# A change to a kernel

A Trainium2 kernel in Tile for eight cores. Each change is traced through the code before it is run; then its result is given, and at the end why.

## The reference

~~~python
import numpy as np
import jax
import jax.numpy as jnp
def _softmax(x, axis=-1):
    return jax.nn.softmax(x, axis=axis)
def _gelu(x):
    return jax.nn.gelu(x, approximate=True)
def _silu(x):
    return jax.nn.silu(x)
def _sigmoid(x):
    return jax.nn.sigmoid(x)
def _layernorm(x, axis=-1, eps=1e-05):
    m = jnp.mean(x, axis=axis, keepdims=True)
    v = jnp.var(x, axis=axis, keepdims=True)
    return (x - m) / jnp.sqrt(v + eps)
def _scatter_add(tgt, idx, src, axis=0):
    return tgt.at[idx].add(src)
def _segment_sum(src, seg, n):
    return jax.ops.segment_sum(src, seg, n)
kernel_name = 'mk_seq_preln_d1_jaxref_r8_780300'
def setup_float32(seed: int=0):
    np.random.seed(seed)
    _w = jnp.asarray
    def _L0_attn_setup():
        import jax, jax.numpy as jnp
        import numpy as np
        NUM_HEADS = 16
        def _l2_normalize_complex(z):
            n = jnp.sqrt(jnp.sum(jnp.abs(z) ** 2, axis=-1, keepdims=True))
            return z / n
        key = jax.random.key(0)
        k1, k2, k3, k4 = jax.random.split(key, 4)
        B, S, D = (4, 512, 256)
        scale = 1.0 / np.sqrt(D)
        return {'x': jax.random.normal(k1, (B, S, D), dtype=jnp.float32), 'W_q': jax.random.normal(k2, (D, D), dtype=jnp.float32) * scale, 'W_kv': jax.random.normal(k3, (D, D), dtype=jnp.float32) * scale, 'W_o': jax.random.normal(k4, (D, D), dtype=jnp.float32) * scale}
    _L0_attn_in = _L0_attn_setup()
    def _L0_ffn_setup():
        import jax, jax.numpy as jnp
        import numpy as np
        B_, S, D = (2, 256, 256)
        F_ = 1024
        R = 16
        H = 16
        HD = D // H
        MOD_SCALE = 0.1
        EPS = 1e-06
        def _rmsnorm(x, w):
            v = jnp.mean(x * x, axis=-1, keepdims=True)
            return x * jax.lax.rsqrt(v + EPS) * w
        def _attention(x, Wq, Wk, Wv, Wo):
            b, s, d = x.shape
            q = (x @ Wq.T).reshape(b, s, H, HD)
            k = (x @ Wk.T).reshape(b, s, H, HD)
            v = (x @ Wv.T).reshape(b, s, H, HD)
            scores = jnp.einsum('bqhd,bkhd->bhqk', q, k) / np.sqrt(HD).astype(np.float32)
            causal = jnp.tril(jnp.ones((s, s), bool))
            scores = jnp.where(causal, scores, jnp.finfo(scores.dtype).min)
            probs = jax.nn.softmax(scores, axis=-1)
            out = jnp.einsum('bhqk,bkhd->bqhd', probs, v).reshape(b, s, d)
            return out @ Wo.T
        key = jax.random.key(0)
        ks = jax.random.split(key, 12)
        sd = 0.02
        return {'hidden_states': jax.random.normal(ks[0], (B_, S, D), jnp.float32), 'ln1_w': jnp.ones((D,), jnp.float32), 'ln2_w': jnp.ones((D,), jnp.float32), 'Wq': jax.random.normal(ks[1], (D, D), jnp.float32) * sd, 'Wk': jax.random.normal(ks[2], (D, D), jnp.float32) * sd, 'Wv': jax.random.normal(ks[3], (D, D), jnp.float32) * sd, 'Wo': jax.random.normal(ks[4], (D, D), jnp.float32) * sd, 'A': jax.random.normal(ks[5], (D, R), jnp.float32) * (0.01 / np.sqrt(D)), 'B': jax.random.normal(ks[6], (R, F_), jnp.float32) * (0.01 / np.sqrt(R)), 'W_in_base': jax.random.normal(ks[7], (F_, D), jnp.float32) * sd, 'W_up_base': jax.random.normal(ks[8], (F_, D), jnp.float32) * sd, 'W_down': jax.random.normal(ks[9], (D, F_), jnp.float32) * sd}
    _L0_ffn_in = _L0_ffn_setup()
    _d = {'L0_attn_x': _L0_attn_in['x'], 'L0_attn_W_q': _L0_attn_in['W_q'], 'L0_attn_W_kv': _L0_attn_in['W_kv'], 'L0_attn_W_o': _L0_attn_in['W_o'], 'L0_ffn_ln1_w': _L0_ffn_in['ln1_w'], 'L0_ffn_ln2_w': _L0_ffn_in['ln2_w'], 'L0_ffn_Wq': _L0_ffn_in['Wq'], 'L0_ffn_Wk': _L0_ffn_in['Wk'], 'L0_ffn_Wv': _L0_ffn_in['Wv'], 'L0_ffn_Wo': _L0_ffn_in['Wo'], 'L0_ffn_A': _L0_ffn_in['A'], 'L0_ffn_B': _L0_ffn_in['B'], 'L0_ffn_W_in_base': _L0_ffn_in['W_in_base'], 'L0_ffn_W_up_base': _L0_ffn_in['W_up_base'], 'L0_ffn_W_down': _L0_ffn_in['W_down']}
    _x0 = _d['L0_attn_x']
    _d['L0_attn_x'] = jax.random.normal(jax.random.fold_in(jax.random.key(0), 1), (1, 1024, 256), dtype=_x0.dtype)
    del _x0
    return _d
def reference_float32(L0_attn_x, L0_attn_W_q, L0_attn_W_kv, L0_attn_W_o, L0_ffn_ln1_w, L0_ffn_ln2_w, L0_ffn_Wq, L0_ffn_Wk, L0_ffn_Wv, L0_ffn_Wo, L0_ffn_A, L0_ffn_B, L0_ffn_W_in_base, L0_ffn_W_up_base, L0_ffn_W_down):
    def _L0_attn_ref(x, W_q, W_kv, W_o):
        import jax, jax.numpy as jnp
        import numpy as np
        NUM_HEADS = 16
        def _l2_normalize_complex(z):
            n = jnp.sqrt(jnp.sum(jnp.abs(z) ** 2, axis=-1, keepdims=True))
            return z / n
        B, S, D = x.shape
        H = NUM_HEADS
        hd = D // H
        q = (x @ W_q.T).reshape(B, S, H, hd)
        kv = (x @ W_kv.T).reshape(B, S, H, hd)
        qf = jnp.fft.fft(q, axis=-1)
        kvf = jnp.fft.fft(kv, axis=-1)
        qf = _l2_normalize_complex(qf)
        kvf = _l2_normalize_complex(kvf)
        kvf = jnp.cumsum(kvf, axis=1)
        qv = qf * kvf
        values_hat = jnp.fft.ifft(qv, axis=-1).real.astype(x.dtype)
        values_hat = values_hat.reshape(B, S, D)
        return values_hat @ W_o.T
    def _L0_ffn_ref(hidden_states, ln1_w, ln2_w, Wq, Wk, Wv, Wo, A, B, W_in_base, W_up_base, W_down):
        import jax, jax.numpy as jnp
        import numpy as np
        B_, S, D = (2, 256, 256)
        F_ = 1024
        R = 16
        H = 16
        HD = D // H
        MOD_SCALE = 0.1
        EPS = 1e-06
        def _rmsnorm(x, w):
            v = jnp.mean(x * x, axis=-1, keepdims=True)
            return x * jax.lax.rsqrt(v + EPS) * w
        def _attention(x, Wq, Wk, Wv, Wo):
            b, s, d = x.shape
            q = (x @ Wq.T).reshape(b, s, H, HD)
            k = (x @ Wk.T).reshape(b, s, H, HD)
            v = (x @ Wv.T).reshape(b, s, H, HD)
            scores = jnp.einsum('bqhd,bkhd->bhqk', q, k) / np.sqrt(HD).astype(np.float32)
            causal = jnp.tril(jnp.ones((s, s), bool))
            scores = jnp.where(causal, scores, jnp.finfo(scores.dtype).min)
            probs = jax.nn.softmax(scores, axis=-1)
            out = jnp.einsum('bhqk,bkhd->bqhd', probs, v).reshape(b, s, d)
            return out @ Wo.T
        residual = hidden_states
        x = _rmsnorm(hidden_states, ln1_w)
        attn = _attention(x, Wq, Wk, Wv, Wo)
        mod = MOD_SCALE * jnp.tanh(attn @ A)
        h = _rmsnorm(residual, ln2_w)
        gate_pre = h @ W_in_base.T + mod * (h @ A) @ B
        gate = jax.nn.silu(gate_pre)
        up = h @ W_up_base.T
        mlp_out = gate * up @ W_down.T
        return residual + mlp_out
    x = L0_attn_x
    x = x + _L0_attn_ref(_layernorm(x, axis=-1), L0_attn_W_q, L0_attn_W_kv, L0_attn_W_o)
    x = x + _L0_ffn_ref(_layernorm(x, axis=-1), L0_ffn_ln1_w, L0_ffn_ln2_w, L0_ffn_Wq, L0_ffn_Wk, L0_ffn_Wv, L0_ffn_Wo, L0_ffn_A, L0_ffn_B, L0_ffn_W_in_base, L0_ffn_W_up_base, L0_ffn_W_down)
    return x
_drawn_inputs = setup_float32
def setup_float32(seed=0):
    import zlib
    import numpy as np
    out = dict(_drawn_inputs(seed))
    spreads = {'L0_ffn_ln1_w': (1.0, 0.6), 'L0_ffn_ln2_w': (1.0, 0.6)}
    factors = {'L0_ffn_Wq': 64.0,
     'L0_ffn_Wk': 64.0,
     'L0_ffn_Wv': 64.0,
     'L0_ffn_Wo': 64.0,
     'L0_ffn_A': 64.0,
     'L0_ffn_B': 64.0,
     'L0_ffn_W_in_base': 3.098,
     'L0_ffn_W_up_base': 3.048,
     'L0_ffn_W_down': 3.063}
    for name, (base, spread) in spreads.items():
        noise = np.random.default_rng([zlib.crc32(name.encode()), seed]).standard_normal(out[name].shape)
        drawn = base * np.exp(spread * noise) if base else spread * noise
        out[name] = jnp.asarray(drawn.astype(out[name].dtype))
    for name, factor in factors.items():
        out[name] = (out[name] * factor).astype(out[name].dtype)
    return out
def setup_inputs():
    return {k: jnp.asarray(v).astype(jnp.bfloat16) for k, v in setup_float32(0).items()}
def reference(**inputs):
    out = reference_float32(**{k: v.astype(jnp.float32) for k, v in inputs.items()})
    return jax.tree.map(lambda v: v.astype(jnp.bfloat16), out)
~~~

## The kernel

This version passes the check below.

~~~python
import numpy as np
import ml_dtypes
from concourse import mybir
import concourse.bass as bass
AF = mybir.ActivationFunctionType
AL = mybir.AluOpType
AX = mybir.AxisListType
BF = mybir.dt.bfloat16
F32 = mybir.dt.float32
EN = mybir.EngineType
NEG = -1.0e30
ONES2 = 1.0019378662109375
ALL8 = ("core_a", "core_b", "hbm")
def input_shard_spec():
    return {"L0_attn_x": (None, ALL8, None)}
def _constants():
    j = np.arange(8)
    d = np.arange(16)
    c = np.cos(2 * np.pi * np.outer(d, j) / 16)
    s = np.sin(2 * np.pi * np.outer(d, j) / 16)
    alt = (-1.0) ** d
    dre, dim = c / 4.0, -s / 4.0
    dim[:, 0] = alt / 4.0
    ga1, ga2, gb = c / 8.0, -c / 8.0, -s / 8.0
    ga1[:, 0] = 1.0 / 16
    ga2[:, 0] = alt / 16
    gb[:, 0] = 0.0
    e8 = np.eye(8)
    dft = np.concatenate([np.kron(e8, dre), np.kron(e8, dim)], 1)
    inv = np.concatenate([np.kron(e8, ga1), np.kron(e8, ga2), np.kron(e8, gb)], 1)
    w = np.array([1.0] + [2.0] * 7)
    ss = np.kron(np.eye(16), np.outer(w, np.ones(8)))
    ident = np.eye(128)
    i = np.arange(128)
    mask = np.where(i[None, :] <= i[:, None], 0.0, NEG)
    def halves(m):
        h = m.reshape(2, 64, 128).transpose(1, 0, 2).reshape(64, 256)
        return np.concatenate([h, h], 0)
    bdm = (i[:, None] // 16 == np.arange(8)[None, :]).astype(float)
    crit = np.concatenate([dft, ident, ss], 1)
    rest = np.concatenate([inv, halves(ident), halves(mask), bdm], 1)
    before = (np.arange(8)[None, :] < np.arange(8)[:, None]).astype(np.float32)
    before = np.ascontiguousarray(np.broadcast_to(before[:, None, :], (8, 128, 8)))
    return crit.astype(ml_dtypes.bfloat16), rest.astype(ml_dtypes.bfloat16), before
def kernel(tc, ins, outs):
    nc = tc.nc
    out = outs[0]
    crit_np, rest_np, before_np = _constants()
    crit_d = nc.inline_tensor(crit_np, name="c_crit")
    rest_d = nc.inline_tensor(rest_np, name="c_rest")
    before_d = nc.inline_tensor(before_np, name="c_before")
    groups = [list(range(8))]
    mm = nc.tensor.matmul
    with tc.sbuf_pool(name="sb", bufs=1) as sb, tc.psum_pool(name="ps", bufs=1) as ps:
        uid = [0]
        def psum(tag, shape, dt=F32):
            uid[0] += 1
            return ps.tile(shape, dt, name=f"{tag}{uid[0]}", tag=tag, bufs={"nat": 2, "st": 3, "o": 1}[tag])
        def act(o, i, func, **kw):
            nc.scalar.activation(out=o, in_=i, func=func, **kw)
        def evac(eng, o, i):
            if eng == "a":
                act(o, i, AF.Copy)
            else:
                nc.vector.tensor_copy(out=o, in_=i)
        def sbt(name, shape, dt=BF):
            return sb.tile(shape, dt, name=name)
        x_sb = sbt("x_sb", [128, 256])
        crit = sbt("crit", [128, 384])
        rest = sbt("rest", [128, 712])
        wq1 = sbt("wq1", [128, 2, 256])
        wkv1 = sbt("wkv1", [128, 2, 256])
        wo1 = sbt("wo1", [128, 2, 256])
        before = sbt("before", [128, 8], F32)
        lnw = sbt("lnw", [128, 4])
        lnf = sbt("lnf", [128, 4], F32)
        wqk = sbt("wqk", [128, 4, 256])
        wv = sbt("wv", [128, 2, 256])
        woa = sbt("woa", [128, 2, 256])
        amat = sbt("amat", [128, 2, 16])
        bmat = sbt("bmat", [16, 1024])
        win = sbt("win", [128, 8, 256])
        wup = sbt("wup", [128, 8, 256])
        wdn = sbt("wdn", [128, 2, 1024])
        tot_all = sbt("tot_all", [128, 8, 2], F32)
        qk = sbt("qk", [128, 2, 8, 128])
        vall = sbt("vall", [128, 8, 34])
        mod_all = sbt("mod_all", [128, 8, 16])
        out_all = sbt("out_all", [128, 8, 256])
        wz = sbt("wz", [128, 128])
        eps = sbt("eps", [128, 2], F32)
        ones = sbt("ones", [128, 128], F32)
        mxt = [sbt(f"mxt{i}", [128, 3, 128]) for i in range(2)]
        dft, ident, ssw = crit[:, 0:128], crit[:, 128:256], crit[:, 256:384]
        inv = rest[:, 0:192]
        idh = rest[:, 192:448].rearrange("p (a b) -> p a b", a=2)
        mkh = rest[:, 448:704].rearrange("p (a b) -> p a b", a=2)
        bdm = rest[:, 704:712]
        order = tc.manual_schedule(engines={EN.PE, EN.Activation, EN.DVE, EN.Pool, EN.SP})
        coll = tc.collective(
            replica_groups=groups,
            shared_outs=[tot_all[:], qk[:], vall[:], mod_all[:], out_all[:]],
            sems=5,
        )
        with order:
            nc.scalar.preload_act_table_set("natural_log_exp_and_others")
            nc.sync.dma_start(out=x_sb[:], in_=ins["L0_attn_x"][0, :, :])
            nc.sync.dma_start(out=crit[:], in_=crit_d[:, :])
            nc.sync.dma_start(out=wkv1[:], in_=ins["L0_attn_W_kv"][:, :].rearrange("(b p) i -> p b i", p=128))
            nc.sync.dma_start(out=wq1[:], in_=ins["L0_attn_W_q"][:, :].rearrange("(b p) i -> p b i", p=128))
            nc.sync.dma_start(out=wo1[:], in_=ins["L0_attn_W_o"][:, :].rearrange("(b p) i -> p b i", p=128))
            nc.sync.dma_start(out=rest[:], in_=rest_d[:, :])
            nc.vector.memset(wz[:].bitcast(F32), 0.0)
            nc.vector.memset(eps[:, 0:1], 1e-5)
            nc.vector.memset(eps[:, 1:2], 1e-11)
            nc.vector.memset(qk[:, 0].rearrange("p a b -> p (a b)").bitcast(F32), 0.0)
            nc.gpsimd.memset(qk[:, 1].rearrange("p a b -> p (a b)").bitcast(F32), ONES2)
            nc.gpsimd.memset(vall[:].rearrange("p a b -> p (a b)").bitcast(F32), ONES2)
            for t in mxt:
                nc.gpsimd.memset(t[:].rearrange("p a b -> p (a b)").bitcast(F32), 0.0)
            nc.vector.memset(ones[:], 1.0)
            for n, key in enumerate(("L0_ffn_Wq", "L0_ffn_Wk")):
                nc.sync.dma_start(out=wqk[:, 2 * n:2 * n + 2, :], in_=ins[key][:, :].rearrange("(b p) i -> p b i", p=128))
            nc.sync.dma_start(out=wv[:], in_=ins["L0_ffn_Wv"][:, :].rearrange("(b p) i -> p b i", p=128))
            nc.sync.dma_start(out=woa[:], in_=ins["L0_ffn_Wo"][:, :].rearrange("(b p) i -> p b i", p=128))
            pid = nc.sync.partition_id()
            nc.sync.dma_start(out=before[:], in_=before_d[bass.ds(pid, 1), :, :].rearrange("a p r -> (a p) r"))
            nc.gpsimd.dma_start(out=amat[:], in_=ins["L0_ffn_A"][:, :].rearrange("(b p) i -> p b i", p=128))
            with nc.allow_non_contiguous_dma(reason="small strided parameter loads"):
                nc.gpsimd.dma_start(out=lnw[:, 0:2], in_=ins["L0_ffn_ln1_w"][:].rearrange("(b p) -> p b", p=128))
                nc.gpsimd.dma_start(out=lnw[:, 2:4], in_=ins["L0_ffn_ln2_w"][:].rearrange("(b p) -> p b", p=128))
            src = ins["L0_ffn_W_in_base"][:, :].rearrange("(b p) i -> p b i", p=128)
            for h in range(4):
                nc.sync.dma_start(out=win[:, 2 * h:2 * h + 2, :], in_=src[:, 2 * h:2 * h + 2, :])
            nc.gpsimd.tensor_copy(out=lnf[:], in_=lnw[:])
            nc.gpsimd.dma_start(out=bmat[:], in_=ins["L0_ffn_B"][:, :])
        with coll as cc, tc.manual_schedule(engines={EN.PE, EN.Activation, EN.DVE, EN.Pool, EN.SP}):
            st6 = sbt("st6", [128, 6], F32)
            mv = sbt("mv", [128, 2], F32)
            rs = sbt("rs", [128, 1], F32)
            xl = sbt("xl", [128, 256])
            nc.vector.bn_stats(out=st6[:], in_=x_sb[:])
            nc.vector.bn_aggr(out=mv[:], in_=st6[:])
            act(rs[:], mv[:, 1:2], AF.Ln, bias=eps[:, 0:1])
            act(rs[:], rs[:], AF.Exp, scale=-0.5)
            nc.vector.tensor_scalar(out=xl[:], in0=x_sb[:], scalar1=mv[:, 0:1], scalar2=rs[:], op0=AL.subtract, op1=AL.mult)
            wf = sbt("wf", [128, 2, 2, 2, 128])
            xt = sbt("xt", [128, 2, 128])
            ob = psum("o", [128, 512])
            def warm(n, dst=None):
                d = psum("st", [128, 128])[:] if dst is None else dst
                for _ in range(n):
                    mm(d, lhsT=wz[:], rhs=wz[:], start=True, stop=True)
            def fold(n, w):
                for ib in range(2):
                    p = psum("st", [128, 2, 128])
                    for o in range(2):
                        mm(p[:, :, 64 * o:64 * o + 64], lhsT=w[:, o, ib * 128:(ib + 1) * 128],
                           rhs=dft.rearrange("p (c f) -> p c f", c=2), start=True, stop=True)
                    evac("ad"[ib], wf[:, n, ib], p[:])
            def spectra(n):
                p = psum("nat", [128, 2, 128])[:]
                for c in range(2):
                    for ib in range(2):
                        mm(p[:, c, :], lhsT=wf[:, n, ib, c, :], rhs=xt[:, ib, :], start=ib == 0, stop=ib == 1)
                sq = sbt(f"sq{n}", [128, 2, 128])
                act(sq[:], p, AF.Square)
                return p, sq
            def norms(n, sq):
                s_p = psum("st", [128, 128])
                for c in range(2):
                    mm(s_p[:], lhsT=ssw, rhs=sq[:, c], start=c == 0, stop=c == 1)
                r = sbt(f"rn{n}", [128, 128], F32)
                act(r[:], s_p[:], AF.Ln)
                act(r[:], r[:], AF.Exp, scale=-0.5)
                return r
            warm(22)
            fold(0, wkv1)
            warm(2)
            xt_p = psum("st", [128, 2, 128], BF)
            for b in range(2):
                nc.tensor.transpose(xt_p[:, b, :], xl[:, b * 128:(b + 1) * 128], ident)
            nc.vector.tensor_copy(out=xt[:], in_=xt_p[:])
            fold(1, wq1)
            spk, sqk = spectra(0)
            wot_p = psum("st", [128, 2, 256], BF)
            for o in range(2):
                for vb in range(2):
                    nc.tensor.transpose(wot_p[:, vb, o * 128:(o + 1) * 128], wo1[:, o, vb * 128:(vb + 1) * 128], ident)
            wot = sbt("wot", [128, 2, 256])
            nc.vector.tensor_copy(out=wot[:], in_=wot_p[:])
            rk = norms(0, sqk)
            spq, sqq = spectra(1)
            wof = sbt("wof", [128, 3, 256])
            def wofold(m):
                p = psum("st", [128, 256])
                for vb in range(2):
                    mm(p[64 * vb:64 * vb + 64, :], lhsT=inv[:, 64 * m:64 * m + 64], rhs=wot[:, vb, :], start=True, stop=True)
                return p
            w0 = wofold(0)
            kn = sbt("kn", [128, 2, 128], F32)
            tot = sbt("tot", [128, 2], F32)
            for c in range(2):
                nc.vector.tensor_tensor_reduce(out=kn[:, c, :], in0=spk[:, c, :], in1=rk[:], scale=1.0, scalar=0.0,
                                               op0=AL.mult, op1=AL.add, accum_out=tot[:, c:c + 1])
            cc.remote_dma_broadcast_einops(tot_all[:], tot[:], remote_sem=cc.sems[0], repeat="R p c -> S p R c")
            cc.wait_inc(cc.sems[0], 16, acquire=[tot_all[:]])
            rq = norms(1, sqq)
            nc.vector.memset(wup[0:1, 0, 0:1], 0.0)
            src = ins["L0_ffn_W_up_base"][:, :].rearrange("(b p) i -> p b i", p=128)
            for h in range(4):
                nc.sync.dma_start(out=wup[:, 2 * h:2 * h + 2, :], in_=src[:, 2 * h:2 * h + 2, :])
            src = ins["L0_ffn_W_down"][:, :].rearrange("(b p) i -> p b i", p=128)
            for b in range(2):
                for h in range(2):
                    nc.sync.dma_start(out=wdn[:, b, 512 * h:512 * h + 512], in_=src[:, b, 512 * h:512 * h + 512])
            act(wof[:, 0], w0[:], AF.Copy)
            w1 = wofold(1)
            act(wof[:, 1], w1[:], AF.Copy)
            w2 = wofold(2)
            act(wof[:, 2], w2[:], AF.Copy)
            x1_p = ob[:, 0:256]
            mm(x1_p, lhsT=ident, rhs=x_sb[:], start=True, stop=False)
            qn = sbt("qn", [128, 2, 128], F32)
            kc = sbt("kc", [128, 2, 128], F32)
            for c in range(2):
                nc.vector.tensor_tensor_scan(out=kc[:, c, :], data0=ones[:], data1=kn[:, c, :], initial=0.0, op0=AL.mult, op1=AL.add)
            nc.vector.tensor_tensor(out=qn[:], in0=spq, in1=rq[:, None, :].to_broadcast([128, 2, 128]), op=AL.mult)
            wqkt = sbt("wqkt", [128, 2, 2, 2, 128])
            for n in range(2):
                tp = psum("st", [128, 2, 256], BF)
                for ib in range(2):
                    for vb in range(2):
                        nc.tensor.transpose(tp[:, ib, vb * 128:(vb + 1) * 128], wqk[:, 2 * n + vb, ib * 128:(ib + 1) * 128], ident)
                for ib in range(2):
                    evac("a", wqkt[:, n, ib].rearrange("p b (s d) -> p b s d", s=8), tp[:, ib].rearrange("p (s b d) -> p b s d", s=8, b=2))
            wint = sbt("wint", [128, 2, 1024])
            wupt = sbt("wupt", [128, 2, 1024])
            wdnt = sbt("wdnt", [128, 8, 256])
            def wtr(dst, src, ib, hf, eng):
                tp = psum("st", [128, 4, 128], BF)
                for f in range(4):
                    nc.tensor.transpose(tp[:, f, :], src[:, 4 * hf + f, ib * 128:(ib + 1) * 128], ident)
                evac(eng, dst[:, ib, 512 * hf:512 * hf + 512].rearrange("p (f c) -> p f c", f=4), tp[:])
            def wtd(q, eng):
                tp = psum("st", [128, 2, 256], BF)
                for f in range(2):
                    for ob in range(2):
                        fb = 2 * q + f
                        nc.tensor.transpose(tp[:, f, ob * 128:(ob + 1) * 128], wdn[:, ob, fb * 128:(fb + 1) * 128], ident)
                evac(eng, wdnt[:, 2 * q:2 * q + 2, :], tp[:])
            wtr(wint, win, 0, 0, "a")
            pm = sbt("pm", [128, 2, 8], F32)
            pref = sbt("pref", [128, 2], F32)
            for c in range(2):
                nc.vector.tensor_tensor_reduce(out=pm[:, c, :], in0=tot_all[:, :, c], in1=before[:], scale=1.0, scalar=0.0,
                                               op0=AL.mult, op1=AL.add, accum_out=pref[:, c:c + 1])
            pr = sbt("pr", [128, 2, 2, 128])
            for c in range(2):
                nc.vector.scalar_tensor_tensor(out=pr[:, c], in0=kc[:, c:c + 1, :].to_broadcast([128, 2, 128]), scalar=pref[:, c:c + 1],
                                               in1=qn[:], op0=AL.add, op1=AL.mult)
            terms = [(0, 0, 0), (0, 1, 2), (1, 0, 2), (1, 1, 1)]
            for n, (kcix, qix, m) in enumerate(terms):
                mm(x1_p, lhsT=pr[:, kcix, qix, :], rhs=wof[:, m, :], start=False, stop=n == 3)
            st6b = sbt("st6b", [128, 6], F32)
            mvb = sbt("mvb", [128, 2], F32)
            rs2 = sbt("rs2", [128, 2], F32)
            nc.vector.bn_stats(out=st6b[:], in_=x1_p)
            nc.vector.bn_aggr(out=mvb[:], in_=st6b[:])
            act(rs2[:, 0:1], mvb[:, 1:2], AF.Ln, scale=1.0 + 1e-6, bias=eps[:, 1:2])
            act(rs2[:, 0:1], rs2[:, 0:1], AF.Exp, scale=-0.5)
            m_p = psum("st", [128, 2, 16])
            for vb in range(2):
                for o in range(2):
                    mm(m_p[:, vb, :], lhsT=woa[:, o, vb * 128:(vb + 1) * 128], rhs=amat[:, o, :], start=o == 0, stop=o == 1)
            m_sb = sbt("m_sb", [128, 2, 16])
            nc.vector.tensor_copy(out=m_sb[:], in_=m_p[:])
            bd = sbt("bd", [128, 2, 8, 16])
            for vb in range(2):
                nc.gpsimd.tensor_tensor(out=bd[:, vb], in0=m_sb[:, vb:vb + 1, :].to_broadcast([128, 8, 16]),
                                        in1=bdm[:, :, None].to_broadcast([128, 8, 16]), op=AL.mult)
            wtr(wint, win, 1, 0, "d")
            wtr(wupt, wup, 1, 1, "a")
            u = sbt("u", [128, 256])
            ut_p = psum("st", [128, 2, 128], BF)
            ut1 = sbt("ut1", [128, 2, 128])
            ut2 = sbt("ut2", [128, 2, 128])
            for b in range(2):
                sl = slice(b * 128, (b + 1) * 128)
                nc.vector.tensor_scalar(out=u[:, sl], in0=x1_p[:, sl], scalar1=mvb[:, 0:1], scalar2=rs2[:, 0:1], op0=AL.subtract, op1=AL.mult)
            for b in range(2):
                nc.tensor.transpose(ut_p[:, b, :], u[:, b * 128:(b + 1) * 128], ident)
            for ib in range(2):
                nc.vector.tensor_scalar(out=ut1[:, ib], in0=ut_p[:, ib], scalar1=lnf[:, ib:ib + 1], scalar2=None, op0=AL.mult)
            wvt_p = psum("st", [128, 2, 256])
            for ib in range(2):
                for vb in range(2):
                    mm(wvt_p[:, ib, vb * 128:(vb + 1) * 128], lhsT=wv[:, vb, ib * 128:(ib + 1) * 128],
                       rhs=bd[:, vb].rearrange("p h c -> p (h c)"), start=True, stop=True)
            wvt = sbt("wvt", [128, 2, 256])
            qk_s = [sbt(f"qk_s{b}", [128, 2, 128]) for b in range(2)]
            for b in range(2):
                p = psum("nat", [128, 2, 128])[:]
                for n in range(2):
                    for ib in range(2):
                        mm(p[:, n, :], lhsT=wqkt[:, n, ib, b, :], rhs=ut1[:, ib, :], start=ib == 0, stop=ib == 1)
                evac("da"[b], qk_s[b][:], p)
            act(wvt[:], wvt_p[:], AF.Copy)
            warm(8)
            v_p = psum("st", [128, 256])
            for ib in range(2):
                mm(v_p[:], lhsT=ut1[:, ib, :], rhs=wvt[:, ib, :], start=ib == 0, stop=ib == 1)
            v_s = sbt("v_s", [128, 256])
            act(v_s[:], v_p[:], AF.Copy)
            for b in range(2):
                cc.remote_dma_broadcast_einops(qk[64 * b:64 * b + 16], qk_s[b][:], remote_sem=cc.sems[1], rearrange="R (S d) g t -> S d g R t")
            cc.remote_dma_broadcast_einops(vall[:, :, 1:33], v_s[:], remote_sem=cc.sems[2], rearrange="R t (S f) -> S t R f")
            cc.wait_inc(cc.sems[1], 32, acquire=[qk[:]])
            cc.wait_inc(cc.sems[2], 16, acquire=[vall[:]])
            for ib in range(2):
                nc.vector.tensor_scalar(out=ut2[:, ib], in0=ut_p[:, ib], scalar1=lnf[:, 2 + ib:3 + ib], scalar2=None, op0=AL.mult)
            act(rs2[:, 1:2], mvb[:, 1:2], AF.Ln, bias=eps[:, 0:1])
            act(rs2[:, 1:2], rs2[:, 1:2], AF.Exp, scale=-0.5)
            r1 = sbt("r1", [128, 2], F32)
            nc.gpsimd.tensor_scalar(out=r1[:, 0:1], in0=rs2[:, 1:2], scalar1=1.0, scalar2=None, op0=AL.add)
            nc.gpsimd.tensor_scalar(out=r1[:, 1:2], in0=mvb[:, 0:1], scalar1=rs2[:, 1:2], scalar2=-1.0, op0=AL.mult, op1=AL.mult)
            res = sbt("res", [128, 256], F32)
            wtr(wint, win, 0, 1, "d")
            warm(6)
            wtr(wint, win, 1, 1, "d")
            warm(6)
            act(res[:], x1_p, AF.Identity, scale=r1[:, 0:1], bias=r1[:, 1:2])
            units = ((3,), (7,), (6,), (5,), (4,), (2,), (0, 1))
            LAST = 2
            N = len(units)
            blocks = [[(j, qt, kt) for j, qt in enumerate(un) for kt in range(qt + 1)] for un in units]
            o_f = ob[:, 0:272].rearrange("p (q c) -> p q c", q=8)
            od = ob[:, 384:512]
            pt = [[sbt(f"pt{i}{h}", [128, 8, 128]) for h in range(2)] for i in range(2)]
            qm = [sbt(f"qm{i}", [128, 3, 128]) for i in range(2)]
            pts, qms = {}, {}
            def rows(h):
                return slice(64 * h, 64 * h + 64)
            def NAT(i, h):
                if i >= N:
                    return []
                p = psum("nat", [128, 1024])
                r = rows(h)
                ops = []
                c = 0
                red = []
                for j, qt in enumerate(units[i]):
                    nk, base = qt + 1, c
                    k = 0
                    while k < nk:
                        n = min(nk - k, 4 - (c // 128) % 4)
                        ops.append(lambda c=c, n=n, k=k, qt=qt, nk=nk: mm(
                            p[:, c:c + 128 * n], lhsT=qk[r, 0, qt, :], rhs=qk[r, 1, k:k + n, :], start=True, stop=k + n != nk))
                        c += 128 * n
                        k += n
                    for z in range(2):
                        ops.append(lambda c=c, z=z: mm(p[:, c - 128:c], lhsT=idh[r, z, :], rhs=mkh[r, z, :], start=False, stop=z == 1))
                    red.append((j, base, c))
                def reduce():
                    for j, c0, c1 in red:
                        nc.vector.tensor_reduce(out=mxt[i % 2][:, j, 32 + 64 * h:33 + 64 * h], in_=p[:, c0:c1], axis=AX.X, op=AL.max, negate=True)
                ops.append(reduce)
                return ops
            def MT(i):
                if i >= N:
                    return
                p = psum("st", [128, 4, 128])
                for j, qt in enumerate(units[i]):
                    mm(p[:, j], lhsT=mxt[i % 2][:, j, :], rhs=ident, start=True, stop=False)
                    mm(p[:, j], lhsT=ident, rhs=qk[:, 0, qt, :], start=False, stop=True)
                n = len(units[i])
                qms[i] = (qm[i % 2][:, 0:n], p[:, 0:n])
            def EV(i):
                if i in qms:
                    act(*qms[i], AF.Copy)
            def ST(i, h, half):
                if not 0 <= i < N:
                    return []
                bl = blocks[i][4 * half:4 * half + 4]
                if not bl:
                    return []
                r = rows(h)
                p = psum("st", [128, 4, 128])
                pts[i, h, half] = (p, len(bl))
                ops = []
                for s, (j, qt, kt) in enumerate(bl):
                    ops.append(lambda s=s, j=j, qt=qt, kt=kt: mm(p[:, s], lhsT=qk[r, 1, kt, :], rhs=qm[i % 2][r, j, :], start=True, stop=kt != qt))
                    if kt == qt:
                        for z in range(2):
                            ops.append(lambda s=s, z=z: mm(p[:, s], lhsT=mkh[r, z, :], rhs=idh[r, z, :], start=False, stop=z == 1))
                return ops
            def EXP(i, h, half):
                if (i, h, half) in pts:
                    p, n = pts[i, h, half]
                    act(pt[i % 2][h][:, 4 * half:4 * half + n, :], p[:, 0:n], AF.Exp, scale=0.25)
            def PV(i, h):
                if not 0 <= i < N:
                    return
                for s, (j, qt, kt) in enumerate(blocks[i]):
                    mm(o_f[:, qt, 17 * h:17 * h + 17], lhsT=pt[i % 2][h][:, s, :], rhs=vall[:, kt, 17 * h:17 * h + 17],
                       start=kt == 0, stop=kt == qt)
            def run(*lists):
                for ops in lists:
                    for op in ops:
                        op()
            ups = sbt("ups", [128, 8, 128])
            base = {}
            def proj(key, w):
                d = psum("nat", [128, 8, 128])
                base[key] = d
                return [lambda fb=fb, ib=ib: mm(d[:, fb, :], lhsT=w[:, ib, fb * 128:(fb + 1) * 128], rhs=ut2[:, ib, :],
                                                start=fb % 4 == 0 and ib == 0, stop=key == "up" and fb % 4 == 3 and ib == 1)
                        for fb in range(8) for ib in range(2)]
            rl = sbt("rl", [128, 8, 2], F32)
            on = sbt("on", [128, 8, 2, 16], F32)
            md = sbt("md", [128, 8, 16])
            def norm(q0, q1):
                nc.vector.reciprocal(out=rl[:, q0:q1], in_=o_f[:, q0:q1, 0:34:33])
                nc.vector.tensor_tensor(out=on[:, q0:q1], in0=o_f[:, q0:q1, 1:33].rearrange("p q (h c) -> p q h c", h=2),
                                        in1=rl[:, q0:q1, :, None].to_broadcast([128, q1 - q0, 2, 16]), op=AL.mult)
                nc.vector.tensor_tensor(out=md[:, q0:q1], in0=on[:, q0:q1, 0], in1=on[:, q0:q1, 1], op=AL.add)
            p0 = psum("nat", [128, 2, 512])
            qt0 = units[0][0]
            for h in range(2):
                mm(p0[:, h, :], lhsT=qk[rows(h), 0, qt0, :], rhs=qk[rows(h), 1, 0:4, :], start=True, stop=False)
            for z in range(2):
                for h in range(2):
                    mm(p0[:, h, 384:512], lhsT=idh[rows(h), z, :], rhs=mkh[rows(h), z, :], start=False, stop=z == 1)
            nc.vector.tensor_reduce(out=mxt[0][:, 0, 32:128:64], in_=p0[:], axis=AX.X, op=AL.max, negate=True)
            run(NAT(1, 0))
            wtr(wupt, wup, 0, 0, "a")
            wtr(wupt, wup, 1, 0, "a")
            MT(0)
            EV(0)
            run(NAT(1, 1))
            wtr(wupt, wup, 0, 1, "a")
            for i in range(N):
                n = NAT(i + 2, 0)
                run(ST(i, 1, 0), n[:1], ST(i, 1, 1), n[1:])
                EXP(i, 1, 0)
                EXP(i, 1, 1)
                PV(i - 1, 0)
                MT(i + 1)
                EV(i + 1)
                n = NAT(i + 2, 1)
                run(n[:1], ST(i, 0, 0), n[1:], ST(i, 0, 1))
                EXP(i, 0, 0)
                EXP(i, 0, 1)
                PV(i, 1)
                if i == N - 1:
                    norm(LAST, 8)
            up = proj("up", wupt)
            run(up)
            PV(N - 1, 0)
            norm(0, LAST)
            gate = proj("gate", wint)
            run(gate[:4])
            nc.scalar.preload_act_table_set("silu_and_others")
            cc.remote_dma_broadcast_einops(mod_all[:], md[:], remote_sem=cc.sems[3], rearrange="R p S c -> S p R c")
            cc.wait_inc(cc.sems[3], 16, acquire=[mod_all[:]])
            up_p, g_p = base["up"], base["gate"]
            nc.vector.tensor_copy(out=ups[:, 0:4], in_=up_p[:, 0:4])
            run(gate[4:])
            wtd(0, "d")
            wtd(1, "a")
            act(ups[:, 4:8], up_p[:, 4:8], AF.Copy)
            wtd(2, "d")
            wtd(3, "a")
            ha_p = psum("st", [16, 128])
            for ib in range(2):
                mm(ha_p[:], lhsT=amat[:, ib, :], rhs=ut2[:, ib, :], start=ib == 0, stop=ib == 1)
            hat = sbt("hat", [16, 128], F32)
            nc.vector.tensor_scalar(out=hat[:], in0=ha_p[:], scalar1=0.1, scalar2=None, op0=AL.mult)
            mod_p = psum("st", [16, 128])
            for r in range(8):
                mm(mod_p[:], lhsT=mod_all[:, r, :], rhs=ident, start=r == 0, stop=r == 7)
            th = sbt("th", [16, 128], F32)
            act(th[:], mod_p[:], AF.Tanh)
            m2 = sbt("m2", [16, 128])
            nc.vector.tensor_tensor(out=m2[:], in0=th[:], in1=hat[:], op=AL.mult)
            gs = sbt("gs", [128, 8, 128])
            gu = sbt("gu", [128, 8, 128])
            y_p = ob[:, 0:256]
            for fb in range(8):
                mm(g_p[:, fb, :], lhsT=bmat[:, fb * 128:(fb + 1) * 128], rhs=m2[:], start=False, stop=fb % 4 == 3)
            for hf in range(2):
                sl = slice(4 * hf, 4 * hf + 4)
                act(gs[:, sl], g_p[:, sl], AF.Silu)
                nc.vector.tensor_tensor(out=gu[:, sl], in0=gs[:, sl], in1=ups[:, sl], op=AL.mult)
                for fb in range(4 * hf, 4 * hf + 4):
                    mm(y_p, lhsT=gu[:, fb, :], rhs=wdnt[:, fb, :], start=fb == 0, stop=fb == 7)
            y = sbt("y", [128, 256])
            nc.vector.tensor_tensor(out=y[:], in0=y_p, in1=res[:], op=AL.add)
            cc.remote_dma_broadcast_einops(out_all[:], y[:], remote_sem=cc.sems[4], repeat="R p f -> S p R f")
            cc.wait_inc(cc.sems[4], 16, acquire=[out_all[:]])
        nc.sync.dma_start(out=out[0, :, :].rearrange("(r p) f -> p r f", r=8, p=128), in_=out_all[:])
~~~

## The check

Each version is built for the chip and then run in the instruction-level simulator with its race detector on. The run must end, and the outputs must be finite and agree with the reference within bounds. A version can fail by a data race, a semaphore race, a deadlock, NaN or inf, wrong values, a read of memory that it has not written, or a refusal by the build. The simulator fills memory that was never written with NaN and refuses most reads of bytes that still belong to an earlier tile. Tile gives a tile its slot at its first write; tiles of one tag take their slots in the order in which the code first writes them, while other ready work may be reordered; a deadlock over slots is found when the kernel is built. The race detector takes semaphore waits and drains, with what follows from them, as order. Queue order serves between TensorE's matmuls and transposes, except in the row-tile case below; on another engine it does not order a compute instruction's write after an earlier compute instruction's read, whatever the distance. It also counts as data races, when nothing orders them, two engines on one PSUM bank and 32-partition quadrant, reads included; two matmuls from different row tiles of one tiling mode into one bank and quadrant; and two Pool instructions in which different Q7 cores both read or both write the same 16 partitions, the cores being counted from each operand's start partition. A wait on an engine's compute instruction covers its earlier compute instructions. Most reads of SBUF or PSUM bytes last written under another tensor's name are refused, padding included.

## Change 1, to the kernel above

~~~diff
--- before.py
+++ after.py
@@ -2,6 +2,7 @@
 import ml_dtypes
 from concourse import mybir
 import concourse.bass as bass
+from concourse.replica_groups import CoreAddress, get_dma_mask_from_physical, logical_to_physical_core_id
 AF = mybir.ActivationFunctionType
 AL = mybir.AluOpType
 AX = mybir.AxisListType
@@ -36,9 +37,13 @@
     def halves(m):
         h = m.reshape(2, 64, 128).transpose(1, 0, 2).reshape(64, 256)
         return np.concatenate([h, h], 0)
+    idh, mkh = halves(ident), halves(mask)
+    for p in (63, 127):
+        idh[p, 128:192], idh[p, 192:256] = 1.0, 0.0
+        mkh[p, 192:256] = NEG
     bdm = (i[:, None] // 16 == np.arange(8)[None, :]).astype(float)
     crit = np.concatenate([dft, ident, ss], 1)
-    rest = np.concatenate([inv, halves(ident), halves(mask), bdm], 1)
+    rest = np.concatenate([inv, idh, mkh, bdm], 1)
     before = (np.arange(8)[None, :] < np.arange(8)[:, None]).astype(np.float32)
     before = np.ascontiguousarray(np.broadcast_to(before[:, None, :], (8, 128, 8)))
     return crit.astype(ml_dtypes.bfloat16), rest.astype(ml_dtypes.bfloat16), before
@@ -250,6 +255,7 @@
                         nc.tensor.transpose(tp[:, f, ob * 128:(ob + 1) * 128], wdn[:, ob, fb * 128:(fb + 1) * 128], ident)
                 evac(eng, wdnt[:, 2 * q:2 * q + 2, :], tp[:])
             wtr(wint, win, 0, 0, "a")
+            wtr(wint, win, 1, 0, "a")
             pm = sbt("pm", [128, 2, 8], F32)
             pref = sbt("pref", [128, 2], F32)
             for c in range(2):
@@ -279,8 +285,8 @@
             for vb in range(2):
                 nc.gpsimd.tensor_tensor(out=bd[:, vb], in0=m_sb[:, vb:vb + 1, :].to_broadcast([128, 8, 16]),
                                         in1=bdm[:, :, None].to_broadcast([128, 8, 16]), op=AL.mult)
-            wtr(wint, win, 1, 0, "d")
-            wtr(wupt, wup, 1, 1, "a")
+            wtr(wint, win, 0, 1, "d")
+            wtr(wint, win, 1, 1, "a")
             u = sbt("u", [128, 256])
             ut_p = psum("st", [128, 2, 128], BF)
             ut1 = sbt("ut1", [128, 2, 128])
@@ -292,6 +298,7 @@
                 nc.tensor.transpose(ut_p[:, b, :], u[:, b * 128:(b + 1) * 128], ident)
             for ib in range(2):
                 nc.vector.tensor_scalar(out=ut1[:, ib], in0=ut_p[:, ib], scalar1=lnf[:, ib:ib + 1], scalar2=None, op0=AL.mult)
+            nc.vector.tensor_scalar(out=ut2[:, 0], in0=ut_p[:, 0], scalar1=lnf[:, 2:3], scalar2=None, op0=AL.mult)
             wvt_p = psum("st", [128, 2, 256])
             for ib in range(2):
                 for vb in range(2):
@@ -306,7 +313,9 @@
                         mm(p[:, n, :], lhsT=wqkt[:, n, ib, b, :], rhs=ut1[:, ib, :], start=ib == 0, stop=ib == 1)
                 evac("da"[b], qk_s[b][:], p)
             act(wvt[:], wvt_p[:], AF.Copy)
-            warm(8)
+            nc.vector.tensor_scalar(out=ut2[:, 1], in0=ut_p[:, 1], scalar1=lnf[:, 3:4], scalar2=None, op0=AL.mult)
+            wtr(wupt, wup, 1, 1, "d")
+            wtr(wupt, wup, 0, 0, "d")
             v_p = psum("st", [128, 256])
             for ib in range(2):
                 mm(v_p[:], lhsT=ut1[:, ib, :], rhs=wvt[:, ib, :], start=ib == 0, stop=ib == 1)
@@ -317,90 +326,94 @@
             cc.remote_dma_broadcast_einops(vall[:, :, 1:33], v_s[:], remote_sem=cc.sems[2], rearrange="R t (S f) -> S t R f")
             cc.wait_inc(cc.sems[1], 32, acquire=[qk[:]])
             cc.wait_inc(cc.sems[2], 16, acquire=[vall[:]])
-            for ib in range(2):
-                nc.vector.tensor_scalar(out=ut2[:, ib], in0=ut_p[:, ib], scalar1=lnf[:, 2 + ib:3 + ib], scalar2=None, op0=AL.mult)
             act(rs2[:, 1:2], mvb[:, 1:2], AF.Ln, bias=eps[:, 0:1])
             act(rs2[:, 1:2], rs2[:, 1:2], AF.Exp, scale=-0.5)
             r1 = sbt("r1", [128, 2], F32)
             nc.gpsimd.tensor_scalar(out=r1[:, 0:1], in0=rs2[:, 1:2], scalar1=1.0, scalar2=None, op0=AL.add)
             nc.gpsimd.tensor_scalar(out=r1[:, 1:2], in0=mvb[:, 0:1], scalar1=rs2[:, 1:2], scalar2=-1.0, op0=AL.mult, op1=AL.mult)
             res = sbt("res", [128, 256], F32)
-            wtr(wint, win, 0, 1, "d")
-            warm(6)
-            wtr(wint, win, 1, 1, "d")
-            warm(6)
+            wtr(wupt, wup, 1, 0, "d")
+            wtr(wupt, wup, 0, 1, "a")
+            wtd(0, "d")
             act(res[:], x1_p, AF.Identity, scale=r1[:, 0:1], bias=r1[:, 1:2])
             units = ((3,), (7,), (6,), (5,), (4,), (2,), (0, 1))
             LAST = 2
-            N = len(units)
             blocks = [[(j, qt, kt) for j, qt in enumerate(un) for kt in range(qt + 1)] for un in units]
             o_f = ob[:, 0:272].rearrange("p (q c) -> p q c", q=8)
-            od = ob[:, 384:512]
             pt = [[sbt(f"pt{i}{h}", [128, 8, 128]) for h in range(2)] for i in range(2)]
             qm = [sbt(f"qm{i}", [128, 3, 128]) for i in range(2)]
             pts, qms = {}, {}
             def rows(h):
                 return slice(64 * h, 64 * h + 64)
-            def NAT(i, h):
-                if i >= N:
-                    return []
-                p = psum("nat", [128, 1024])
+            def diag(p, r, c, natural):
+                ops = []
+                for z in range(2):
+                    k = slice(64 * z, 64 * z + 64)
+                    w, x = (idh[r, z, :], mkh[r, z, k]) if natural else (mkh[r, z, :], idh[r, z, k])
+                    ops.append(lambda z=z, w=w, x=x: mm(p[:, c + 64 * z:c + 64 * z + 64], lhsT=w, rhs=x, start=False, stop=z == 1))
+                return ops
+            def fill(i, h, p):
                 r = rows(h)
-                ops = []
-                c = 0
-                red = []
+                ops, red, c = [], [], 0
                 for j, qt in enumerate(units[i]):
-                    nk, base = qt + 1, c
-                    k = 0
+                    nk, base, k = qt + 1, c, 0
                     while k < nk:
                         n = min(nk - k, 4 - (c // 128) % 4)
                         ops.append(lambda c=c, n=n, k=k, qt=qt, nk=nk: mm(
                             p[:, c:c + 128 * n], lhsT=qk[r, 0, qt, :], rhs=qk[r, 1, k:k + n, :], start=True, stop=k + n != nk))
                         c += 128 * n
                         k += n
-                    for z in range(2):
-                        ops.append(lambda c=c, z=z: mm(p[:, c - 128:c], lhsT=idh[r, z, :], rhs=mkh[r, z, :], start=False, stop=z == 1))
+                    ops += diag(p, r, c - 128, True)
                     red.append((j, base, c))
+                return ops, red
+            def NAT(i, h):
+                p = psum("nat", [128, 1024])
+                ops, red = fill(i, h, p)
                 def reduce():
                     for j, c0, c1 in red:
                         nc.vector.tensor_reduce(out=mxt[i % 2][:, j, 32 + 64 * h:33 + 64 * h], in_=p[:, c0:c1], axis=AX.X, op=AL.max, negate=True)
-                ops.append(reduce)
-                return ops
+                return ops + [reduce]
+            def NAT2(i):
+                p = psum("nat", [128, 2, 512])
+                a, red = fill(i, 0, p[:, 0])
+                b, _ = fill(i, 1, p[:, 1])
+                zipped(a, b)
+                for j, c0, c1 in red:
+                    nc.vector.tensor_reduce(out=mxt[i % 2][:, j, 32:128:64], in_=p[:, :, c0:c1], axis=AX.X, op=AL.max, negate=True)
             def MT(i):
-                if i >= N:
-                    return
                 p = psum("st", [128, 4, 128])
                 for j, qt in enumerate(units[i]):
                     mm(p[:, j], lhsT=mxt[i % 2][:, j, :], rhs=ident, start=True, stop=False)
                     mm(p[:, j], lhsT=ident, rhs=qk[:, 0, qt, :], start=False, stop=True)
                 n = len(units[i])
                 qms[i] = (qm[i % 2][:, 0:n], p[:, 0:n])
-            def EV(i):
-                if i in qms:
-                    act(*qms[i], AF.Copy)
-            def ST(i, h, half):
-                if not 0 <= i < N:
-                    return []
+            def EV(i, eng="a"):
+                evac(eng, *qms[i])
+            def ST(i, h, half=None):
+                if half is None:
+                    return ST(i, h, 0) + ST(i, h, 1)
                 bl = blocks[i][4 * half:4 * half + 4]
                 if not bl:
                     return []
                 r = rows(h)
-                p = psum("st", [128, 4, 128])
-                pts[i, h, half] = (p, len(bl))
+                p = psum("st", [128, 512])
+                pts[i, h, half] = (p[:].rearrange("p (s q) -> p s q", s=4), len(bl))
                 ops = []
                 for s, (j, qt, kt) in enumerate(bl):
-                    ops.append(lambda s=s, j=j, qt=qt, kt=kt: mm(p[:, s], lhsT=qk[r, 1, kt, :], rhs=qm[i % 2][r, j, :], start=True, stop=kt != qt))
+                    ops.append(lambda s=s, j=j, qt=qt, kt=kt: mm(p[:, 128 * s:128 * s + 128], lhsT=qk[r, 1, kt, :], rhs=qm[i % 2][r, j, :], start=True, stop=kt != qt))
                     if kt == qt:
-                        for z in range(2):
-                            ops.append(lambda s=s, z=z: mm(p[:, s], lhsT=mkh[r, z, :], rhs=idh[r, z, :], start=False, stop=z == 1))
+                        ops += diag(p, r, 128 * s, False)
                 return ops
             def EXP(i, h, half):
                 if (i, h, half) in pts:
                     p, n = pts[i, h, half]
                     act(pt[i % 2][h][:, 4 * half:4 * half + n, :], p[:, 0:n], AF.Exp, scale=0.25)
+            def zipped(a, b):
+                for k in range(max(len(a), len(b))):
+                    for ops in (a, b):
+                        if k < len(ops):
+                            ops[k]()
             def PV(i, h):
-                if not 0 <= i < N:
-                    return
                 for s, (j, qt, kt) in enumerate(blocks[i]):
                     mm(o_f[:, qt, 17 * h:17 * h + 17], lhsT=pt[i % 2][h][:, s, :], rhs=vall[:, kt, 17 * h:17 * h + 17],
                        start=kt == 0, stop=kt == qt)
@@ -424,40 +437,80 @@
                 nc.vector.tensor_tensor(out=on[:, q0:q1], in0=o_f[:, q0:q1, 1:33].rearrange("p q (h c) -> p q h c", h=2),
                                         in1=rl[:, q0:q1, :, None].to_broadcast([128, q1 - q0, 2, 16]), op=AL.mult)
                 nc.vector.tensor_tensor(out=md[:, q0:q1], in0=on[:, q0:q1, 0], in1=on[:, q0:q1, 1], op=AL.add)
-            p0 = psum("nat", [128, 2, 512])
-            qt0 = units[0][0]
-            for h in range(2):
-                mm(p0[:, h, :], lhsT=qk[rows(h), 0, qt0, :], rhs=qk[rows(h), 1, 0:4, :], start=True, stop=False)
-            for z in range(2):
-                for h in range(2):
-                    mm(p0[:, h, 384:512], lhsT=idh[rows(h), z, :], rhs=mkh[rows(h), z, :], start=False, stop=z == 1)
-            nc.vector.tensor_reduce(out=mxt[0][:, 0, 32:128:64], in_=p0[:], axis=AX.X, op=AL.max, negate=True)
+            NAT2(0)
             run(NAT(1, 0))
-            wtr(wupt, wup, 0, 0, "a")
-            wtr(wupt, wup, 1, 0, "a")
             MT(0)
             EV(0)
             run(NAT(1, 1))
-            wtr(wupt, wup, 0, 1, "a")
-            for i in range(N):
-                n = NAT(i + 2, 0)
-                run(ST(i, 1, 0), n[:1], ST(i, 1, 1), n[1:])
-                EXP(i, 1, 0)
-                EXP(i, 1, 1)
-                PV(i - 1, 0)
-                MT(i + 1)
-                EV(i + 1)
-                n = NAT(i + 2, 1)
-                run(n[:1], ST(i, 0, 0), n[1:], ST(i, 0, 1))
-                EXP(i, 0, 0)
-                EXP(i, 0, 1)
-                PV(i, 1)
-                if i == N - 1:
-                    norm(LAST, 8)
+            zipped(NAT(2, 0), ST(0, 1))
+            EXP(0, 1, 0)
+            run(ST(0, 0))
+            EXP(0, 0, 0)
+            MT(1)
+            EV(1)
+            run(NAT(2, 1))
+            PV(0, 1)
+            PV(0, 0)
+            zipped(NAT(3, 0), ST(1, 1))
+            EXP(1, 1, 0)
+            EXP(1, 1, 1)
+            zipped(NAT(3, 1), ST(1, 0))
+            MT(2)
+            EXP(1, 0, 0)
+            EV(2)
+            EXP(1, 0, 1)
+            run(NAT(4, 0))
+            PV(1, 1)
+            zipped(NAT(4, 1), ST(2, 0))
+            MT(3)
+            EXP(2, 0, 0)
+            EV(3)
+            EXP(2, 0, 1)
+            PV(1, 0)
+            NAT2(5)
+            run(ST(2, 1))
+            EXP(2, 1, 0)
+            EXP(2, 1, 1)
+            PV(2, 0)
+            NAT2(6)
+            MT(4)
+            zipped(ST(3, 0, 0), ST(3, 1, 0))
+            EXP(3, 0, 0)
+            EV(4)
+            EXP(3, 1, 0)
+            PV(2, 1)
+            zipped(ST(3, 0, 1), ST(3, 1, 1))
+            EXP(3, 0, 1)
+            EXP(3, 1, 1)
+            MT(5)
+            EV(5, "d")
+            zipped(ST(4, 0, 0), ST(4, 1, 0))
+            EXP(4, 0, 0)
+            EXP(4, 1, 0)
+            PV(3, 0)
+            PV(3, 1)
+            MT(6)
+            EV(6, "d")
+            zipped(ST(4, 0, 1), ST(4, 1, 1))
+            EXP(4, 0, 1)
+            EXP(4, 1, 1)
+            zipped(ST(5, 0), ST(5, 1))
+            EXP(5, 0, 0)
+            EXP(5, 1, 0)
+            PV(4, 0)
+            PV(4, 1)
+            zipped(ST(6, 0), ST(6, 1))
+            EXP(6, 0, 0)
+            EXP(6, 1, 0)
             up = proj("up", wupt)
-            run(up)
-            PV(N - 1, 0)
+            run(up[:8])
+            PV(5, 0)
+            PV(5, 1)
+            norm(LAST, 8)
+            PV(6, 0)
+            PV(6, 1)
             norm(0, LAST)
+            run(up[8:])
             gate = proj("gate", wint)
             run(gate[:4])
             nc.scalar.preload_act_table_set("silu_and_others")
@@ -466,7 +519,6 @@
             up_p, g_p = base["up"], base["gate"]
             nc.vector.tensor_copy(out=ups[:, 0:4], in_=up_p[:, 0:4])
             run(gate[4:])
-            wtd(0, "d")
             wtd(1, "a")
             act(ups[:, 4:8], up_p[:, 4:8], AF.Copy)
             wtd(2, "d")
@@ -496,6 +548,17 @@
                     mm(y_p, lhsT=gu[:, fb, :], rhs=wdnt[:, fb, :], start=fb == 0, stop=fb == 7)
             y = sbt("y", [128, 256])
             nc.vector.tensor_tensor(out=y[:], in0=y_p, in1=res[:], op=AL.add)
-            cc.remote_dma_broadcast_einops(out_all[:], y[:], remote_sem=cc.sems[4], repeat="R p f -> S p R f")
-            cc.wait_inc(cc.sems[4], 16, acquire=[out_all[:]])
-        nc.sync.dma_start(out=out[0, :, :].rearrange("(r p) f -> p r f", r=8, p=128), in_=out_all[:])
+            for arm in tc.SwitchCoreId([EN.Pool, EN.SP]):
+                rank = arm.logical % 8
+                me = logical_to_physical_core_id(arm.logical, arm.node_id_4)
+                root = logical_to_physical_core_id(arm.logical - rank, arm.node_id_4)
+                dst = CoreAddress.from_physical(root)
+                mask = get_dma_mask_from_physical(me, root)
+                cc.remote_dma(out_all[:, rank, :], y[:], remote_sem=cc.sems[4], pid=dst.pnc, routing_id=dst.rid, dma_engine_mask=mask)
+                if rank == 0:
+                    total = 0
+                    for r in range(8):
+                        src = logical_to_physical_core_id(arm.logical + r, arm.node_id_4)
+                        total += bin(get_dma_mask_from_physical(src, root)).count("1")
+                    cc.wait_inc(cc.sems[4], total, acquire=[out_all[:]])
+                    nc.sync.dma_start(out=out[0, :, :].rearrange("(r p) f -> p r f", r=8, p=128), in_=out_all[:])
~~~

### Trace

1. The diff, in order.
- Imports: `CoreAddress` and two core-id helpers.
- `_constants`: rows 63 and 127 of `idh` and `mkh` are edited; `rest` keeps 712 columns.
- `wtr` calls for `wint` and `wupt` move earlier (tag "st"); three `warm` calls go.
- `ut2` is written beside `ut1`, from `ut_p`; `wtd(0, "d")` moves earlier.
- `diag` writes the mask in 64-column halves; `fill`, `NAT2` and `zipped` are new; the bounds checks on `i` go.
- The unit loop becomes a hand-written list over `mxt`, `qm`, `pt`, tags "nat" and "st", and `ob`.
- `up` is split at 8 operations around `PV(5)`, `norm`, `PV(6)`.
- The final broadcast becomes `cc.remote_dma` to rank 0, with a wait and the output DMA in that arm.

2. Does the half-width mask still cover the triangle? Natural, z=0: keys 0..63 get `mask[p, key]` for queries 0..63; queries 64..127 need none. z=1: keys 64..127. Queries 64..126 get their own mask rows. Row 63 now has `idh[p, 128:192] = 1` and `mkh[p, 192:256] = NEG`, so queries 0..63 get NEG on all these keys. Query 127 loses its identity entry, but mask row 127 is all 0. Transposed: z=0 writes queries 0..63 with all 128 keys from `mkh[r,0,:]`; z=1 writes queries 64..127, where row 63 of `idh` is 0 on the right half, so the NEG there contributes 0. Both are equal to the full mask.

3. Do the written bits survive? Each diagonal pair follows its own start matmul before the next start in that bank. Unit 6: start on columns 0..127, diagonal, start on 128..383 (clears bits, keeps data), diagonal on 256..383. On a chip, columns without a stop are harmless: the Trainium skill's PSUM page says last_mm has no observable effect. Closed.

4. Do row tiles meet in a bank? `NAT2` puts h=0 in `p[:, 0]` and h=1 in `p[:, 1]`, 512 fp32 each, so separate banks. Zipped `ST` calls have separate "st" tiles, and "nat" tiles hold their own two banks. Closed.

5. Slots of "st" (3). Before attention, `ut_p` and `wvt_p` are live together and both are read before `wtr(wupt, wup, 1, 1, "d")`. In the list: `ST(1,0)` has two tiles and `MT(2)` is the third, then `EXP(1,0,0)`, `EV(2)`, `EXP(1,0,1)`. `ST(2,0)` with `MT(3)`: three, then read. `MT(4)`, `ST(3,0,0)`, `ST(3,1,0)`: three, then read. Later pairs hold at most two plus nothing unread. Each "nat" tile is reduced before its second successor. No fourth live tile, no cycle.

6. Are the double buffers `mxt[i % 2]` respected? A reduce of unit i+2 must come after `MT(i)`. `NAT(2,0)` follows `MT(0)`; `NAT(3,0)` follows `MT(1)`; `NAT(4,0)` follows `MT(2)`; `NAT2(5)` follows `MT(3)`. Then the list reads `NAT2(6)` and only afterwards `MT(4)`. 6 % 2 = 4 % 2 = 0. `NAT2(6)` ends by writing `mxt[i % 2][:, j, 32:128:64]` for j=0 and 1, whereas `MT(4)` reads `mxt[0][:, 0, :]`. So the maxima of query tile 4 are replaced by those of query tile 0 before they are used. `mxt` has two tiles, `for i in range(2)`, and the diff leaves that line. Tile orders the matmul after the second reduce, so there is no race; the data is simply another unit's.

7. Is that harmless, since softmax does not depend on the shift? It is harmless only while exp stays in range. The weights `Wq` and `Wk` have spread 0.02 * 64 = 1.28; over 256 normalised inputs, times the spread of `ln1_w`, q and k entries are around 25 to 30. A 16-term product has spread of some 3000, and after `scale=0.25` about 800. The row maximum of tile 0 query p, over p+1 keys with another q vector, differs from that of tile 4 by hundreds. The exponent passes +88 in many rows and lies far below -100 in others. So `pt` gets inf, or a whole row of zeros.

8. What follows in `norm`? Inf in `pt` gives inf or NaN in `o_f`; reciprocal of inf is 0, and 0 times inf is NaN. A zero row gives 1/0 = inf and 0 times inf, again NaN. `md[:, 4]` carries it to `mod_all` on core 4, then through the matmul with `ident`, `th`, `m2`, `g_p`, `y` to the output. Not finite.

9. `qm` next: `EV(2)` after `ST(0)`, `EV(3)` after `ST(1)`, `EV(4)` after `ST(2)`, `EV(5)` after `ST(3)`. But `EV(6, "d")` writes `qm[0][:, 0:2]` before `zipped(ST(4, 0, 1), ST(4, 1, 1))`, which reads `qm[0][r, 0, :]` for the block (0, 4, 4). The diagonal block of tile 4 is thus made with the query of tile 0: a second fault in the same unit, and its scores exceed a shift that never saw those keys.

10. `pt`: `EXP(2,0,0)` after `PV(0,0)`, `EXP(3,0,0)` after `PV(1,0)`, `EXP(4,0,0)` after `PV(2,1)`, `EXP(5)` after `PV(3,1)`, `EXP(6)` after `PV(4,1)`. In order.

11. The rest: `norm(LAST, 8)` comes after every unit of tiles 2..7, `norm(0, LAST)` after `PV(6)`. `wdnt`, `wupt` and `wint` are each filled in all their halves before `proj`. On rank 0 the total is summed from the same masks the senders use. How the builder treats the arms is left out of the printed lines.

12. Forecast: the build and the semaphores find nothing certain to object to; on every schedule `MT(4)` takes the shift of unit 6, exp overflows or whole rows vanish, and NaN or inf appears in the attention of tile 4. Finite wrong values would need scores far smaller than these weights give.

Verdict before the run: it produces NaN or inf (chance of passing: 3 in 100).

### Result

The version produced NaN or inf.

~~~text
concourse.bass_interp.WorkerFailure: Worker process crashed during simulation: 1 (exit code 1), 2 (exit code 1), 3 (exit code 1), 4 (exit code 1), 5 (exit code 1), 6 (exit code 1), 7 (exit code 1), 8 (exit code 1)
Worker 1 raised bass_rust.NonfiniteError: dt.float32@st65_687_set:[[512, 128], [1, 512]]_acted has 1311 nonfinite elements, 2.00042724609375%
(The other workers' errors are in this exception's `raised`, and on stderr.)
~~~

## Trying a fix

Steps 6 and 9 found this. Counting the `psum` calls makes `st65` the score tile of `ST(4, 0, 0)`; its 128 by 512 values go through `EXP(4, 0, 0)`, and 1311 are nonfinite. `MT(4)` must precede `NAT2(6)`, and `EV(6, "d")` must follow both second halves of `ST(4)`.

~~~diff
--- before.py
+++ after.py
@@ -473,6 +473,6 @@
             EXP(2, 1, 1)
             PV(2, 0)
+            MT(4)
             NAT2(6)
-            MT(4)
             zipped(ST(3, 0, 0), ST(3, 1, 0))
             EXP(3, 0, 0)
@@ -490,7 +490,7 @@
             PV(3, 0)
             PV(3, 1)
+            zipped(ST(4, 0, 1), ST(4, 1, 1))
             MT(6)
             EV(6, "d")
-            zipped(ST(4, 0, 1), ST(4, 1, 1))
             EXP(4, 0, 1)
             EXP(4, 1, 1)
~~~

`MT(4)` now reads `mxt[0]` before unit 6 rewrites it, and every `ST(4)` matmul reads `qm[0]` before `EV(6, "d")`. Three "st" slots still suffice: the moved `MT(6)` reuses the slot that `EXP(4, 1, 0)` frees, and no count changes. The main risk is the closing `SwitchCoreId` block, where the earlier failure hid whether the counts match and whether rank 0 alone may write the output. Chance of passing: 84 in 100.

The patched version passed the check.

The run confirms that the two reorderings together satisfy the check, and that rank 0's wait and output write pass it; the patched version was not run on a chip. The patch cures the fault: each shift and query is read before it is overwritten. No run tested the `EV(6, "d")` hunk alone. The printed list shows no third place to mend.

## Why change 1 failed

The rule comes from the code: two `mxt` tiles and two `qm` tiles serve units of equal parity. So the reduce of unit i+2 must follow `MT(i)`, and `EV(i + 2)` must follow every `ST(i)`. The first kernel's loop kept both: `NAT(i + 2, 0)` came in trip i, after trip i-1 had called `MT(i)`, and `EV(i + 2)` came in trip i+1.

On a chip the same shifts would enter the same exponentials, so a run there would be harmed (not run).

The trace in hindsight. The forecast was right, and step 6 decided it. Step 11 is false on one point: `wtd(1, "a")`, `wtd(2, "d")` and `wtd(3, "a")` stand after `run(gate[4:])`, so `wdnt` is not full before `proj`. That does no harm, since only the later `y_p` matmuls read it. Step 1 also errs on one call: `wtr(wupt, wup, 1, 1, ...)` moves later, not earlier. Neither slip touches the verdict. The result bears out step 7's estimate that exp goes out of range. The way through `norm` to the output in step 8 is not run, since the simulator stopped at the first exp of unit 4. Step 9's second fault is real in the code, but that first exp comes before `EV(6, "d")`, so the message does not show it. Step 11 left the builder's treatment of the arms open; the pass answers that for the checker only.

To carry over. When a loop over units becomes a hand-ordered list, check for each buffer indexed `i % 2` that every reader of unit i stands before the first writer of unit i+2. Tile orders accesses as written, so a wrong order gives another unit's data and no race.
